# A change to a kernel

A Trainium2 kernel in raw Bass. Each change is traced through the code before it is run; then its result is given, and at the end why.

## The inputs

From the reference program:

~~~python
kernel_name = 'mk_adaln_ffn_d1_seqx_r2_412dc3'
~~~

The reference program's inputs, by name, type and shape:

~~~text
x: float32 [32, 128, 512]
itok_B_0_63: int32 [32]
L0_cond_W: float32 [64, 512, 512]
L0_cond_b: float32 [64, 512]
L0_ffn_w_gate: float32 [1536, 512]
L0_ffn_w_up: float32 [1536, 512]
L0_ffn_w_down: float32 [512, 1536]
~~~

## The kernel

This version passes the check below. Parts that the changes do not touch are left out, as marked.

~~~python
from contextlib import ExitStack
import concourse.bass as bass
from concourse import mybir
B, S, H = 32, 128, 512
CATS = 64
INNER = 1536
BLOCK = 32
P = 128
CHUNK = 512
CHUNKS = B * S // CHUNK
BPC = CHUNK // S
KH = H // P
NT = INNER // P
ROW = NT * CHUNK
PIECE_TILES = 3
PIECE = PIECE_TILES * CHUNK
Q = NT // PIECE_TILES
PIECES = Q * CHUNKS
WCOLS = INNER * H // P
WBLOCKS = WCOLS // BLOCK
TILE_BLOCKS = 512 // BLOCK
SLICES = 3
WSLICES = WCOLS // 512
BANKS = 6
PASS1 = (6, 5, 6, 5, 6, 6, 0, 0)
LEAD = 8
RING = 4
SPILLED = 19
KEPT = PIECES - SPILLED
AHEAD = 6
PASS2 = {5: (0, 0, 3, 4), 6: (4, 4, 4, 4), 7: (4, 4, 1, 0)}
MSLOTS = 4
ACT_MAG = 3
TURNED = 7
LOCAL = 4
LOADED = PIECES - LOCAL
UP_SLOTS = (5, 0, 1, 2, 3, 4, 6, 5, 0, 1, 2, 3, 4, 6, 5, 0, 1, 2, 3, 4, 6, 5, 0, 1, 2, 6, 3, 4)
EVEN_AT, ODD_AT = 21, 22
WARM = 11
ACT_QMAX = 32767.0
W_QMAX = 7.0
TINY = 1e-12
ROUND = 1.5 * 2.0 ** 23
ROUND32 = ROUND * 32
RMAX = bass.bass_isa.ReduceOp.max
def adaln_ffn(nc, x, cats, cond_w, cond_b, w_gate, w_up, w_down, out):
    f32, f16, i16 = mybir.dt.float32, mybir.dt.float16, mybir.dt.int16
    i32, u16, bf16 = mybir.dt.int32, mybir.dt.uint16, mybir.dt.bfloat16
    ALU, ACT, AX = mybir.AluOpType, mybir.ActivationFunctionType, mybir.AxisListType
    gate_dram = nc.dram_tensor("gate_scratch", (PIECES, P, PIECE), f32, kind="Internal").ap()
    up_dram = nc.dram_tensor("up_scratch", (PIECES, P, PIECE), f32, kind="Internal").ap()
    prod_dram = nc.dram_tensor("product_scratch", (SPILLED, P, PIECE), f32, kind="Internal").ap()
    ctx = ExitStack()
    with ctx:
        arena = ctx.enter_context(nc.sbuf_tensor("arena", [P, 207 * 1024], mybir.dt.uint8))
        base = nc.sbuf_base - 207 * 1024
        def place(name, offset, shape, dt):
            return nc.alloc_sbuf_tensor_at(name, [P] + shape, dt, offset=base + offset)
        K = 1024
        wt_gate = place("wt_gate", 0, [2, KH, INNER], f16)
        prod_ring = place("prod_ring", 0, [RING, PIECE], f32)
        prod_kept = place("prod_kept", 24 * K, [KEPT - 2 * RING, PIECE], f32)
        cond_head = place("cond_head", 24 * K, [CHUNKS - 1, KH, CHUNK], f32)
        xq_head = place("xq_head", 24 * K, [CHUNKS - 1, KH, 2, CHUNK], f16)
        bias_rows = place("bias_rows", 80 * K, [H], f32)
        onehot = place("onehot", 82 * K, [B], f32)
        xcode = place("xcode", 84 * K, [KH * CHUNK], i16)
        wd_tile = place("wd_tile", 88 * K, [INNER], f32)
        ramp = place("ramp", 94 * K, [32], f32)
        ramp_turned = place("ramp_turned", 94 * K + 128, [32], f32)
        code = place("code", 80 * K, [2, PIECE], i16)
        sigq = place("sigq", 86 * K, [PIECE], u16)
        cmag = place("cmag", 89 * K, [2, PIECE], i16)
        act_codes = place("act_codes", 0, [PIECES, PIECE], i16)
        wt_up = place("wt_up", 96 * K, [2, KH, INNER], f16)
        wt_down = place("wt_down", 120 * K, [2, NT, H], f16)
        w_ring = place("w_ring", 96 * K, [BPC, KH, H], f32)
        x_ring = place("x_ring", 128 * K, [BPC, H], f32)
        xt = place("xt", 136 * K, [2, KH, S], f32)
        R = 144 * K
        wf = place("wf", R, [WSLICES, 512], f32)
# ... lines 82 to 101 left out
        C = R + 56 * K
# ... lines 103 to 106 left out
        bias = place("bias", C + 5376, [B, KH], f32)
# ... lines 108 to 114 left out
        NS = 48
# ... lines 116 to 118 left out
        def cond_chunk_at(i):
            last = isinstance(i, int) and i == CHUNKS - 1
            return cond_last[:, 0:1, :, :] if last else cond_head[:, bass.ds(i, 1), :, :]
        def xq_at(i, part):
            last = isinstance(i, int) and i == CHUNKS - 1
            return xq_last[:, 0:1, :, part, :] if last else xq_head[:, bass.ds(i, 1), :, part, :]
        def act_piece(n):
            return act_codes[:, bass.ds(n, 1), :].rearrange("p a n -> p (a n)")
        def gate_piece(j):
            return (j + LEAD) % PIECES
        def product_at(j):
            if j >= PIECES - RING:
                return gate_ring[:, j % RING, :]
            return prod_ring[:, j % RING, :] if j < SPILLED + RING else prod_kept[:, j - SPILLED - RING, :]
        def back_slot(k):
            return (k + RING) % AHEAD
        def up_place(p):
            slot = UP_SLOTS[p]
            return up_ring[:, slot, :] if slot < AHEAD else up_extra[:, slot - AHEAD, :]
        def up_before(p):
            return max((i for i in range(p) if UP_SLOTS[i] == UP_SLOTS[p]), default=None)
        def up_count(p):
            return 16 * UP_SLOTS[:p + 1].count(UP_SLOTS[p])
        def max_piece(k):
            return (k + 2) % PIECES
        def load_of(k):
            return k if k < LOADED - 2 else k - LOCAL
        def max_of(p):
            return p if p < LOADED - 2 else p + LOCAL
        def up_again(q):
            return up_place(LOADED - 2 + q % 2)
        def gate_again(q):
            return (gate_odd if q % 2 else gate_even)[:, :]
        def o_slot(h, q):
            if h == 0:
                return o_even[:, q, :, :, :]
            return o_odd_head[:, q, :, :, :] if q < Q // 2 else o_odd_tail[:, q - Q // 2, :, :, :]
        def stored(n, side):
            return 16 * (PIECES // 2 * side + Q // 2 * (n // Q) + n % Q // 2 + 1)
        def mag_by_act(j):
            return j % ACT_MAG == 0
        def mags_to(j):
            return sum(mag_by_act(i) == mag_by_act(j) for i in range(j + 1))
        def due(count, at, of):
            return -(-(at + 1) * count // of) + -at * count // of
        names = iter(range(NS))
        def scalar_column():
            n = next(names)
            return scal[:, n:n + 1]
        psum = [ctx.enter_context(nc.psum_tensor(f"bank{n}", [P, CHUNK], f32)) for n in range(6)]
        wt_bank = ctx.enter_context(nc.psum_tensor("wt_bank", [P, 2, KH, P], f16))
        bias_bank = ctx.enter_context(nc.psum_tensor("bias_bank", [P, 512], f32))
        def up_bank(i, n):
            if isinstance(i, int) and i == 2 * CHUNKS - 1 and n >= BANKS:
                return bias_bank[:, :] if n % 2 else wt_bank[:, :, :, :].rearrange("p h k n -> p (h k n)").bitcast(f32)
            return psum[n % BANKS][:, :]
        def down_bank(h, r):
            if h == 0:
                return psum[r][:, :]
            if r < 2:
                return psum[BPC + r][:, :]
            if r == 2:
                return wt_bank[:, :, :, :].rearrange("p h k n -> p (h k n)").bitcast(f32)
            return bias_bank[:, :]
        TURN_BANKS = (wt_bank, bias_bank, psum[5], psum[4], psum[3], psum[2])
        def turn_bank(n):
            bank = TURN_BANKS[n if n < len(TURN_BANKS) else n % 2]
            if bank is wt_bank:
                return wt_bank[:, :, :, :]
            return bank[:, :].bitcast(f16).rearrange("p (h k n) -> p h k n", h=2, k=KH)
        def sem(name):
            return ctx.enter_context(nc.semaphore(name))
        idx_in, bias_in, wgate_in, wup_in = sem("idx_in"), sem("bias_in"), sem("wgate_in"), sem("wup_in")
        w_in = [sem(f"w_in{n}") for n in range(BPC)]
        x_in = [sem(f"x_in{n}") for n in range(BPC)]
        ident_made, kx_made = sem("ident_made"), sem("kx_made")
        onehot_made, bias_summed, bias_ready = sem("onehot_made"), sem("bias_summed"), sem("bias_ready")
        x_turned, x_copied = sem("x_turned"), sem("x_copied")
        cond_done, cond_copied = sem("cond_done"), sem("cond_copied")
        last_half_done, last_half_copied = sem("last_half_done"), sem("last_half_copied")
        w_scaled, w_rounded, w_stepped = sem("w_scaled"), sem("w_rounded"), sem("w_stepped")
        w_high, w_low = sem("w_high"), sem("w_low")
        w_turned, w_copied = sem("w_turned"), sem("w_copied")
        wt_ready = [sem(f"wt_ready{n}") for n in range(SLICES)]
        wscale_ready = sem("wscale_ready")
# ... lines 204 to 245 left out
        R_X, R_GATE, R_ACT, R_UP, R_PROD = 1, 2, 3, 4, 5
# ... lines 247 to 251 left out
        def piece_rows(dram, n):
            return dram[bass.ds(n, 1), :, :].rearrange("a p n -> (a p) n")
        def held(eng, value):
            if not isinstance(value, int):
                eng.compute_val(value)
            return value
        block = ctx.enter_context(nc.Block())
        @block.sync
        def _(sp):
            def load_x_batch(i, r, first):
                b = BPC * i + r
                if not first:
                    turned = held(sp, b - BPC + 1)
                    sp.wait_ge(idx_in, 16)
                    sp.wait_ge(x_turned, turned)
                sp.dma_start(x_ring[:, r, :],
                             x_flat[bass.ds(b, 1), :, :].rearrange("a s d -> (a s) d")).then_inc(x_in[r], 16)
            def load_w_batch(i, r, first):
                b = BPC * i + r
                cat = sp.value_load(cat_id[0:1, bass.ds(b, 1)], min_val=0, max_val=CATS - 1)
                sp.wait_ge(idx_in, 16)
                if not first:
                    sp.wait_ge(cond_done, b - BPC + 1)
                sp.dma_start(w_ring[:, r, :, :],
                             cond_w[bass.ds(cat, 1), :, :].rearrange("a (p k) h -> p (a k) h", k=KH))\
                    .then_inc(w_in[r], 16)
            sp.dma_start(cat_id[0:1, :], cats.rearrange("(a n) -> a n", a=1)).then_inc(idx_in, 16)
            for r in range(2):
                load_x_batch(0, r, True)
            sp.wait_ge(idx_in, 16)
            for r in range(BPC):
                load_w_batch(0, r, True)
                if r < BPC - 2:
                    load_x_batch(0, r + 2, True)
            def load_chunk(i, gate_parts):
                for r in range(BPC):
                    load_x_batch(i, r, False)
                    load_w_batch(i, r, False)
                    if r in gate_parts:
                        at = SLICES * gate_parts[r]
                        sp.dma_start(wf[:, at:at + SLICES, :], wg_view[:, at:at + SLICES, :]).then_inc(wgate_in, 16)
            load_chunk(1, {3: 0})
            load_chunk(2, {0: 1, 1: 2, 3: 3})
# ... lines 295 to 306 left out
            def load_gate(j):
                n = gate_piece(j)
                sp.wait_ge(stage_out[n % Q % 2], stored(n, 0))
                sp.dma_start(gate_ring[:, j % RING, :], piece_rows(gate_dram, n)).then_inc(gate_in[j % RING], 16)
            def store_product(j):
                sp.wait_ge(product_made, j + 1)
                sp.dma_start(piece_rows(prod_dram, j), prod_ring[:, j % RING, :]).then_inc(product_out[j % RING], 16)
# ... lines 314 to 328 left out
            def load_up(p):
                n, before = max_piece(max_of(p)), up_before(p)
                if p < AHEAD:
                    sp.wait_ge(act_made, PIECES - AHEAD + p + 1)
                elif before is not None:
                    sp.wait_ge(umag_made, max_of(before) + 1)
                else:
                    sp.wait_ge(tile_done, 2 * NT * CHUNKS)
                sp.wait_ge(stage_out[n % Q % 2], stored(n, 1))
                sp.dma_start(up_place(p), piece_rows(up_dram, n)).then_inc(up_in[UP_SLOTS[p]], 16)
            def load_gate_again(n, q):
                sp.dma_start(gate_again(q), piece_rows(gate_dram, n)).then_inc(gate_again_in[q % 2], 16)
            def load_again(n, q):
                sp.dma_start(up_again(q), piece_rows(up_dram, n)).then_inc(up_again_in[q % 2], 16)
                load_gate_again(n, q)
            def load_x(b, r):
                sp.dma_start(x_res[:, r % 2, :], x_flat[bass.ds(b, 1), :, :].rearrange("a s d -> (a s) d"))\
                    .then_inc(xres_in[r % 2], 16)
# ... lines 347 to 366 left out
            for n in range(Q + 1, 2 * Q + 1):
                sp.wait_ge(ucode_made, n + 1)
                sp.wait_ge(sgn_made, n + 1)
                load_again(n + 2, n)
            def finish_chunk(i, pairs_left, last):
                for r in range(BPC):
                    if r < pairs_left:
# ... lines 374 to 393 left out
        def _(pool):
            def over_partitions(which):
                pool.wait_ge(part_max, which + 1)
                nc.gpsimd.partition_all_reduce(am[which], pm[which], P, RMAX).then_inc(all_max, 1)
            for which in range(PROD + 1):
                over_partitions(which)
        @block.scalar
        def _(act):
            act.dma_start(cat_row[0:CATS, :], cats.rearrange("(a n) -> a n", a=1).to_broadcast([CATS, B]))\
                .then_inc(bias_in, 16)
            act.dma_start(bias_rows[0:CATS, :], cond_b).then_inc(bias_in, 16)
            def copy_xt(i, r, first):
                b = BPC * i + r
                act.wait_ge(x_turned, b + 1)
                if not first or r >= 2:
                    act.wait_ge(cond_done, b - 1)
                nc.scalar.activation(xt[:, r % 2, :, :], psum[4 + r % 2][:, :].rearrange("p (k s) -> p k s", k=KH),
                                     ACT.Copy).then_inc(x_copied, 1)
            def high_part(w, n, slot, used):
                act.wait_ge(w_stepped, WSLICES * w + n + 1)
                if used:
                    act.wait_ge(wt_ready[slot], used)
                nc.scalar.activation(wparts[:, bass.ds(slot, 1), 0, :].rearrange("p a c -> p (a c)"),
                                     wf[:, bass.ds(n, 1), :].rearrange("p a c -> p (a c)"),
                                     ACT.Copy, scale=w_mul[w]).then_inc(w_high, 1)
            def copy_wt(n):
                act.wait_ge(w_turned, n + 1)
                nc.scalar.activation(wt_gate[:, :, :, n * P:(n + 1) * P], turn_bank(n), ACT.Copy).then_inc(w_copied, 1)
            def turn_wt(w, it, j):
                n = WSLICES * w + SLICES * it + j
                act.wait_ge(w_low, n + 1)
                for h in range(2):
                    if w == 1:
                        dst = wt_up[:, h, :, bass.ds((SLICES * it + j) * P, P)]
                    else:
                        dst = wt_down[:, h, 4 * j:4 * j + 4, bass.ds(it * P, P)]
                    act.dma_start(dst, wparts[:, j, h, :], transpose=True).then_inc(wt_ready[j], 16)
            def cond_chunk(i, first, weights=None):
                for r in range(BPC):
                    copy_xt(i, r, first)
                    if weights == 1 and r == 1:
                        act.wait_ge(wscale_ready, 1)
                    if weights is not None and r >= weights:
                        high_part(0, BPC * (i - 4) + r - 1, BPC * (i - 4) + r - 1, 0)
# ... lines 438 to 447 left out
            for n in range(2):
                copy_wt(n)
            act.wait_ge(kx_made, 1)
            for k in range(1, KH):
                nc.scalar.activation(xcode[:, k * CHUNK:(k + 1) * CHUNK], cond_head[:, 0, k, :], ACT.Copy, scale=k_x)\
# ... lines 453 to 455 left out
            def copy_tile(i, n, first, dram, side):
                q, t = n // PIECE_TILES, NT * i + n
                done = 16 * (Q // 2) * i + 16 * (q // 2)
                if n % PIECE_TILES == 0 and (not first or q >= 2):
                    act.wait_ge(stage_out[q % 2], done)
                    act.wait_ge(piece_maxed, Q * i + q - 1)
                act.wait_ge(tile_done, t + 1)
# ... lines 463 to 495 left out
            def gate_code(j):
                act.wait_ge(scale_ready, R_GATE)
                act.wait_ge(gate_in[j % RING], 16 * (j // RING) + 16)
                if j >= 2:
                    act.wait_ge(sig_made, j - 1)
                    act.wait_ge(mag_scalar if mag_by_act(j - 2) else mag_vector, mags_to(j - 2))
                nc.scalar.activation(code[:, j % 2, :], gate_ring[:, j % RING, :], ACT.Copy, scale=k_g)\
                    .then_inc(code_made, 1)
            def sigmoid(j):
                act.wait_ge(code_made, j + 1)
                if j >= 2:
                    act.wait_ge(sigq_made, j - 1)
                nc.scalar.activation(sig[:, j % 2, :], code[:, j % 2, :], ACT.Sigmoid, scale=s_g)\
                    .then_inc(sig_made, 1)
            def code_magnitude(j):
                act.wait_ge(code_made, j + 1)
                if j >= 2:
                    act.wait_ge(product_made, j - 1)
                nc.scalar.activation(cmag[:, j % 2, :], code[:, j % 2, :], ACT.Abs).then_inc(mag_scalar, 1)
# ... lines 515 to 548 left out
            HEAD, TAIL = slice(0, CHUNK), slice(CHUNK, PIECE)
            def first_up_codes(cols, signs, codes):
                nc.scalar.activation(sgn[:, 0, cols], gate_again(0)[:, cols], ACT.Sign).then_inc(signs, 1)
                nc.scalar.activation(ocode[:, 0, cols], up_again(0)[:, cols], ACT.Copy, scale=k_u).then_inc(codes, 1)
            def up_codes(i, first):
                for q in range(1 if first else 0, Q):
                    act.wait_ge(gate_again_in[q % 2], 32 * i + (16 if q < 2 else 32))
                    if not first or q >= 2:
                        act.wait_ge(signed_made, Q * i + q - 1)
                    nc.scalar.activation(sgn[:, q % 2, :], gate_again(q), ACT.Sign).then_inc(sgn_made, 1)
                    if not first or q >= 2:
                        act.wait_ge(up_again_in[q % 2], 32 * i + (0 if q < 2 else 16))
                    if not first or q >= 2:
                        act.wait_ge(o_ready, Q * i + q - 1)
                    nc.scalar.activation(ocode[:, q % 2, :], up_again(q), ACT.Copy, scale=k_u)\
                        .then_inc(ucode_made, 1)
# ... lines 565 to 571 left out
            for k in range(PIECES - 2, PIECES):
                up_magnitude(k)
            first_up_codes(TAIL, sgn_made, ucode_made)
            act.wait_ge(umag_made, PIECES)
            up_codes(0, True)
            with act.Fori(1, CHUNKS) as i:
                up_codes(i, False)
        @block.tensor
        def _(pe):
            pe.wait_ge(ident_made, 1)
            def turn_x(i, r, first):
                b = BPC * i + r
                pe.wait_ge(x_in[r], 16 * i + 16)
                if not first or r >= 2:
                    pe.wait_ge(x_copied, b - 1)
                by_part = x_ring[:, r, :].rearrange("s (p k) -> s k p", k=KH)
                for k in range(KH):
                    mm = nc.tensor.transpose(psum[4 + r % 2][:, k * S:(k + 1) * S], by_part[:, k, :], ident32[:, :])
                mm.then_inc(x_turned, 1)
            def cond_matmul(i, r, first, last=False):
                b = BPC * i + r
                pe.wait_ge(x_copied, b + 1)
                pe.wait_ge(w_in[r], 16 * i + 16)
                if not first:
                    pe.wait_ge(cond_copied, b - BPC + 1)
                if last:
                    pe.wait_ge(cond_copied, B - BPC + 1)
                for m in range(KH):
                    bank = psum[0] if last and m < KH // 2 else psum[r]
                    for k in range(KH):
                        mm = nc.tensor.matmul(bank[:, m * S:(m + 1) * S], w_ring[:, r, k, m * P:(m + 1) * P],
                                              xt[:, r % 2, k, :], start=(k == 0), stop=(k == KH - 1))
                    if last and m == KH // 2 - 1:
                        mm.then_inc(last_half_done, 1)
                mm.then_inc(cond_done, 1)
            def turn_w(n):
                pe.wait_ge(w_low, n + 1)
                if n >= len(TURN_BANKS):
                    pe.wait_ge(w_copied, n - 5 if n < len(TURN_BANKS) + 2 else n - 1)
                elif TURN_BANKS[n] is psum[3]:
                    pe.wait_ge(cond_copied, B)
                elif TURN_BANKS[n] is psum[2]:
                    pe.wait_ge(cond_copied, B - 1)
                elif TURN_BANKS[n] is psum[4] or TURN_BANKS[n] is psum[5]:
                    pe.wait_ge(x_copied, B)
                for h in range(2):
                    for k in range(KH):
                        mm = nc.tensor.transpose(turn_bank(n)[:, h, k, :], wparts[:, n, h, k * P:(k + 1) * P], ident16[:, :])
                mm.then_inc(w_turned, 1)
            def cond_chunk(i, first, last):
                for r in range(BPC):
                    if r < BPC - 1:
                        turn_x(i, r + 1, first)
                    elif not last:
                        turn_x(i + 1, 0, False)
                    cond_matmul(i, r, first, last and r == BPC - 1)
            turn_x(0, 0, True)
            pe.wait_ge(onehot_made, 1)
            for m in range(KH):
                mm = nc.tensor.matmul(bias_bank[:, m * B:(m + 1) * B], bias_rows[0:CATS, m * P:(m + 1) * P],
                                      onehot[0:CATS, :], start=True, stop=True)
            mm.then_inc(bias_summed, 1)
            cond_chunk(0, True, False)
            with pe.Fori(1, CHUNKS - 1) as i:
                cond_chunk(i, False, False)
            cond_chunk(CHUNKS - 1, False, True)
            def tile_matmul(i, c, n, wt, first):
                t = NT * i + n
                bank = up_bank(i, n)
                if isinstance(i, int) and i == 2 * CHUNKS - 1 and n >= BANKS:
                    if n >= BANKS + 2:
                        pe.wait_ge(tile_copied, t - 1)
                elif not first or n >= BANKS:
                    pe.wait_ge(tile_copied, t - BANKS + 1)
                for k in range(KH):
# ... lines 647 to 652 left out
                    mm = nc.tensor.matmul(bank, w_lo, x_hi, start=False, stop=(k == KH - 1))
                mm.then_inc(tile_done, 1)
            def gate_chunk(i):
                first = isinstance(i, int) and i == 0
                if not first:
                    pe.wait_ge(xq_ready, KH + i)
                for n in range(NT):
                    if first:
                        pe.wait_ge(w_copied, max(n + 1, len(TURN_BANKS) if n >= 2 else 0))
                    tile_matmul(i, i, n, wt_gate, first)
                    if first and n < WSLICES - TURNED:
                        turn_w(TURNED + n)
            pe.wait_ge(ident_made, 2)
            for n in range(TURNED):
                turn_w(n)
# ... lines 668 to 678 left out
            def down_tile(h, q, r, t):
                k, bank = PIECE_TILES * q + t, down_bank(h, r)
                o_hi, o_lo = (o_slot(h, q)[:, part, t, r * P:(r + 1) * P] for part in range(2))
                nc.tensor.matmul(bank, o_hi, wt_down[:, 0, k, :], start=(k == 0), stop=False)
                nc.tensor.matmul(bank, o_hi, wt_down[:, 1, k, :], start=False, stop=False)
                return nc.tensor.matmul(bank, o_lo, wt_down[:, 0, k, :], start=False, stop=(k == NT - 1))
            def first_piece():
                for t in range(PIECE_TILES):
                    if t < PIECE_TILES - 1:
                        pe.wait_ge(third_ready, t + 1)
                    else:
                        pe.wait_ge(o_ready, 1)
                    for r in range(BPC):
                        mm = down_tile(0, 0, r, t)
                mm.then_inc(piece_used, 1)
            def down_quarter(i, h, q, first):
                pe.wait_ge(o_ready, Q * i + q + 1)
                for r in range(BPC):
                    if q == 0 and not first:
                        pe.wait_ge(y_made, BPC * (i - 2) + r + 1)
                    for t in range(PIECE_TILES):
                        mm = down_tile(h, q, r, t)
                    if q == Q - 1:
                        mm.then_inc(out_done, 1)
                if q < Q - 1:
                    mm.then_inc(piece_used, 1)
            for j in range(SLICES):
                pe.wait_ge(wt_ready[j], 64 * KH)
# ... lines 707 to 719 left out
                        down_quarter(2 * pair + h, h, q, False)
        @block.vector
        def _(dve):
            steps = [0]
            def link(ins):
                steps[0] += 1
                ins.then_inc(scalar_step, 1)
                dve.wait_ge(scalar_step, steps[0])
            V = nc.vector
            link(V.memset(ramp[:, 0:1], 0.0))
            link(V.memset(ident32[:, :], 0.0))
            for n in (1, 2, 4, 8, 16):
                link(V.tensor_scalar(ramp[:, n:2 * n], ramp[:, 0:n], float(n), None, ALU.add))
            link(V.transpose(ramp_turned[:, :], ramp[:, :]))
            for g in range(P // 32):
                mine = slice(32 * g, 32 * g + 32)
                done = V.tensor_scalar(ident32[mine, mine], ramp[mine, :], ramp_turned[mine, 0:1], None, ALU.is_equal)
                if g < P // 32 - 1:
                    link(done)
            done.then_inc(ident_made, 1)
            dve.wait_ge(ident_made, 1)
            for g in range(CATS // 32):
                mine = slice(32 * g, 32 * g + 32)
                link(V.tensor_scalar(part_f[mine, :], ramp_turned[mine, 0:1], 32.0 * g, None, ALU.add))
            V.tensor_copy(ident16[:, :], ident32[:, :]).then_inc(ident_made, 1)
            dve.wait_ge(bias_in, 32)
            link(V.tensor_copy(cat_f[0:CATS, :], cat_row[0:CATS, :]))
            V.tensor_scalar(onehot[0:CATS, :], cat_f[0:CATS, :], part_f[0:CATS, 0:1], None,
                            ALU.is_equal).then_inc(onehot_made, 1)
            def weight_steps(w, which):
                link(V.tensor_scalar(wstep[:, w, :], wstep[:, w, :], 1.0 / W_QMAX, TINY, ALU.mult, ALU.max))
                link(V.reciprocal(wrecip[:, w, :], wstep[:, w, :]))
                V.tensor_reduce(pm[which], wstep[:, w, :], AX.X, ALU.max).then_inc(part_max, 1)
            def weight_scale(w, which):
                dve.wait_ge(all_max, which + 1)
                mul_i, div_i, e_i = (a.bitcast(i32) for a in (w_mul[w], w_div[w], tmp[1]))
                link(V.tensor_scalar(tmp[0], am[which], W_QMAX, None, ALU.mult))
                link(V.tensor_scalar(e_i, tmp[0].bitcast(i32), 23, None, ALU.logical_shift_right))
                link(V.tensor_scalar(tmp[2].bitcast(i32), e_i, -1.0, 268.0, ALU.mult, ALU.add))
                link(V.tensor_scalar(mul_i, tmp[2].bitcast(i32), 23, None, ALU.logical_shift_left))
                link(V.tensor_scalar(tmp[2].bitcast(i32), e_i, 14.0, None, ALU.subtract))
                steps[0] += 1
                V.tensor_scalar(div_i, tmp[2].bitcast(i32), 23, None, ALU.logical_shift_left).then_inc(scalar_step, 1)
                dve.wait_ge(scalar_step, steps[0])
                V.tensor_copy(tmp[0], am[which]).then_inc(wscale_ready, 1)
            def blocks(a, w, n):
                return a[:, w, bass.ds(n * TILE_BLOCKS, TILE_BLOCKS)].unsqueeze(2).to_broadcast([P, TILE_BLOCKS, BLOCK])
            def quantise_slice(w, n):
                count = WSLICES * w + n + 1
                flat = wf[:, bass.ds(n, 1), :].rearrange("p a c -> p (a c)")
                by_block = wf[:, bass.ds(n, 1), :].rearrange("p a (g e) -> p (a g) e", e=BLOCK)
                V.tensor_tensor(by_block, by_block, blocks(wrecip, w, n), ALU.mult).then_inc(w_scaled, 1)
                dve.wait_ge(w_scaled, count)
                V.tensor_scalar(flat, flat, ROUND, ROUND, ALU.add, ALU.subtract).then_inc(w_rounded, 1)
                dve.wait_ge(w_rounded, count)
                V.tensor_tensor(by_block, by_block, blocks(wstep, w, n), ALU.mult).then_inc(w_stepped, 1)
            def low_part(w, n, slot):
                dve.wait_ge(w_high, WSLICES * w + n + 1)
                dve.wait_ge(w_stepped, WSLICES * w + n + 1)
                high, low = (wparts[:, bass.ds(slot, 1), h, :].rearrange("p a c -> p (a c)") for h in range(2))
                V.scalar_tensor_tensor(out=low, in0=wf[:, bass.ds(n, 1), :].rearrange("p a c -> p (a c)"),
                                       scalar=w_mul[w], in1=high, op0=ALU.mult, op1=ALU.subtract).then_inc(w_low, 1)
            def add_bias(i, r):
                b = BPC * i + r
                dve.wait_ge(cond_done, b + 1)
                V.tensor_tensor(cond_chunk_at(i)[:, :, :, r * S:(r + 1) * S].rearrange("p a k s -> p (a k) s"),
                                psum[r][:, :].rearrange("p (k s) -> p k s", k=KH),
                                bias[:, bass.ds(b, 1), :].rearrange("p a k -> p (a k)").unsqueeze(2).to_broadcast([P, KH, S]),
                                ALU.add).then_inc(cond_copied, 1)
            def cond_chunk(i, weights=None, between=None):
                for r in range(BPC):
                    if weights is not None:
                        n = BPC * (i - 4) + r
                        quantise_slice(0, n)
                        if r >= weights:
                            low_part(0, n - 2, n - 2)
                    add_bias(i, r)
                    if between:
                        between(r)
                dve.wait_ge(cond_copied, BPC * i + BPC)
                V.tensor_reduce(cond_max[:, bass.ds(i, 1)],
                                cond_chunk_at(i).rearrange("p a k s -> p (a k s)"),
                                AX.X, ALU.max, apply_absolute_value=True)
            dve.wait_ge(bias_summed, 1)
            link(V.tensor_copy(bias[:, :, :], bias_bank[:, 0:KH * B].rearrange("p (k b) -> p b k", k=KH)))
            cond_chunk(0)
            def gate_blocks(m):
                dve.wait_ge(wgate_in, 16 * m + 16)
                part = WBLOCKS // KH
                V.tensor_reduce(wstep[:, 0, m * part:(m + 1) * part],
                                wf[:, SLICES * m:SLICES * (m + 1), :].rearrange("p n (g e) -> p (n g) e", e=BLOCK),
                                AX.X, ALU.max, apply_absolute_value=True).then_inc(wblocks_maxed, 1)
            def in_chunk_3(r):
                if r < 3:
                    gate_blocks(r + 1)
                if r == 2:
                    dve.wait_ge(wblocks_maxed, KH)
                    weight_steps(0, WG)
                if r == 3:
                    weight_scale(0, WG)
# ... lines 820 to 823 left out
            with dve.Fori(5, CHUNKS - 1) as i:
                cond_chunk(i, 0)
            def last_max(at, cols, ks=slice(0, KH)):
                link(V.tensor_reduce(cond_max[:, at:at + 1], cond_last[:, 0, ks, cols], AX.XY, ALU.max,
                                     apply_absolute_value=True))
            old = (BPC - 1) * S
            for r in range(BPC - 1):
                if r < 2:
                    low_part(0, WSLICES - 2 + r, WSLICES - 2 + r)
                add_bias(CHUNKS - 1, r)
            dve.wait_ge(cond_copied, B - 1)
            last_max(CHUNKS - 1, slice(0, old))
            for half in range(2):
# ... lines 837 to 839 left out
                else:
                    dve.wait_ge(cond_done, B)
                V.tensor_tensor(cond_last[:, 0, ks, old:CHUNK],
                                psum[half * (BPC - 1)][:, ks.start * S:ks.stop * S].rearrange("p (k s) -> p k s", s=S),
                                bias[:, B - 1, ks].unsqueeze(2).to_broadcast([P, KH // 2, S]),
                                ALU.add).then_inc(cond_copied if half else last_half_copied, 1)
                if half == 0:
                    dve.wait_ge(last_half_copied, 1)
                else:
                    dve.wait_ge(cond_copied, B)
                last_max(CHUNKS + half, slice(old, CHUNK), ks)
            V.tensor_reduce(pm[COND], cond_max[:, :], AX.X, ALU.max).then_inc(part_max, 1)
            dve.wait_ge(all_max, COND + 1)
            link(V.tensor_scalar(s_x, am[COND], 1.0 / ACT_QMAX, TINY, ALU.mult, ALU.max))
            V.reciprocal(k_x, s_x).then_inc(kx_made, 1)
            dve.wait_ge(kx_made, 1)
            def split_codes(i, k=None):
                ks = slice(0, KH) if k is None else slice(k, k + 1)
                code = xcode[:, ks.start * CHUNK:ks.stop * CHUNK].rearrange("p (k s) -> p k s", s=CHUNK)
                count = KH + i if k is None else k + 1
                high, low = (xq_at(i, h)[:, :, ks, :].rearrange("p a k s -> p (a k) s") for h in range(2))
                V.tensor_scalar(high, code, ROUND32, ROUND32, ALU.add, ALU.subtract).then_inc(xhigh_made, 1)
                dve.wait_ge(xhigh_made, count)
                V.tensor_tensor(low, code, high, ALU.subtract).then_inc(xq_ready, 1)
                dve.wait_ge(xq_ready, count)
            def x_codes(i):
                whole = cond_chunk_at(i).rearrange("p a k s -> p (a k s)")
                V.tensor_scalar(xcode[:, :], whole, k_x, None, ALU.mult).then_inc(xcode_made, 1)
                dve.wait_ge(xcode_made, i + 1)
                split_codes(i)
            def piece_max(i, q, side):
                dve.wait_ge(tile_copied, NT * (CHUNKS * side + i) + PIECE_TILES * (q + 1))
                V.tensor_reduce(tile_max[:, side, bass.ds(Q * i + q, 1)], stage[:, q % 2, :, :].rearrange("p t c -> p (t c)"),
                                AX.X, ALU.max, apply_absolute_value=True).then_inc(piece_maxed, 1)
            def last_piece_max(side):
                for n, (a, b) in enumerate(((0, PIECE_TILES - 1), (PIECE_TILES - 1, PIECE_TILES))):
                    if n and side:
                        dve.wait_ge(tile_done, 2 * NT * CHUNKS)
                        part = up_bank(2 * CHUNKS - 1, NT - 1)
                    else:
                        dve.wait_ge(tile_copied, NT * CHUNKS * (side + 1) - PIECE_TILES + b)
                        part = stage[:, 1, a:b, :].rearrange("p t c -> p (t c)")
                    V.tensor_reduce(tile_max[:, side, PIECES - 1 + n:PIECES + n], part,
                                    AX.X, ALU.max, apply_absolute_value=True)\
                        .then_inc(piece_maxed if n else part_maxed, 1)
            def down_blocks(i):
                dve.wait_ge(wdown_tile_in, 16 * i + 16)
                V.tensor_reduce(wstep[:, 2, bass.ds(i * (WBLOCKS // KH), WBLOCKS // KH)],
                                wd_tile[:, :].rearrange("p (g e) -> p g e", e=BLOCK),
                                AX.X, ALU.max, apply_absolute_value=True).then_inc(wdown_maxed, 1)
            def gate_chunk(i, w):
                it = i if w == 1 else i - 4
# ... lines 892 to 904 left out
            def late_chunk(i, w, which):
# ... lines 906 to 919 left out
                if w == 1:
                    down_blocks(i)
            V.tensor_scalar(xcode[:, 0:CHUNK], cond_head[:, 0, 0, :], k_x, None, ALU.mult).then_inc(xcode_made, 1)
            dve.wait_ge(xcode_made, 1)
            for k in range(KH):
# ... lines 925 to 944 left out
            def step_from_max(which, values, unit, step, factor, meanwhile=None):
                V.tensor_reduce(pm[which], values, AX.X, ALU.max).then_inc(part_max, 1)
                if meanwhile:
                    meanwhile()
                dve.wait_ge(all_max, which + 1)
                link(V.tensor_scalar(step, am[which], per_code, TINY, ALU.mult, ALU.max))
                link(V.reciprocal(tmp[1], step))
                V.tensor_scalar(factor, tmp[1], unit, None, ALU.mult).then_inc(scale_ready, 1)
# ... lines 953 to 961 left out
            def code_magnitude(j):
                dve.wait_ge(code_made, j + 1)
                if j >= 2:
                    dve.wait_ge(product_made, j - 1)
                V.tensor_scalar(cmag[:, j % 2, :], code[:, j % 2, :], -1.0, None, ALU.mult).then_inc(neg_made, 1)
                dve.wait_ge(neg_made, mags_to(j))
                V.tensor_tensor(cmag[:, j % 2, :], code[:, j % 2, :], cmag[:, j % 2, :], ALU.max).then_inc(mag_vector, 1)
# ... lines 969 to 1031 left out
            def product_max(k):
                dve.wait_ge(umag_made, k + 1)
                if k >= 2:
                    dve.wait_ge(max_used, k - 1)
                V.tensor_tensor_reduce(junk[:, k % 2, :], act_piece(max_piece(k)), umag[:, k % MSLOTS, :], 1.0, 0.0,
                                       ALU.mult, ALU.max, o_max[:, k:k + 1]).then_inc(max_used, 1)
# ... lines 1038 to 1042 left out
            def signed_up(i, q):
                dve.wait_ge(ucode_made, Q * i + q + 1)
                dve.wait_ge(sgn_made, Q * i + q + 1)
                V.tensor_tensor(ocode[:, q % 2, :], ocode[:, q % 2, :], sgn[:, q % 2, :], ALU.mult).then_inc(signed_made, 1)
            def signed_third(t):
                cols = slice(t * CHUNK, (t + 1) * CHUNK)
                if t < 2:
                    dve.wait_ge(ucode_made if t else head_codes, 1)
                    dve.wait_ge(sgn_made if t else head_signs, 1)
                V.tensor_tensor(ocode[:, 0, cols], ocode[:, 0, cols], sgn[:, 0, cols], ALU.mult)\
                    .then_inc(signed_made if t == PIECE_TILES - 1 else third_signed, 1)
            step_from_max(PROD, o_max[:, :], c_o, s_o, k_o, lambda: signed_third(0))
            dve.wait_ge(scale_ready, R_PROD)
            def first_codes():
                for t in range(PIECE_TILES):
                    cols, last = slice(t * CHUNK, (t + 1) * CHUNK), t == PIECE_TILES - 1
                    high, low = (o_slot(0, 0)[:, part, t, :] for part in range(2))
                    if t:
                        signed_third(t)
                    dve.wait_ge(signed_made if last else third_signed, 1 if last else t + 1)
                    V.scalar_tensor_tensor(out=ocode[:, 0, cols], in0=act_codes[:, 0, cols], scalar=k_o,
                                           in1=ocode[:, 0, cols], op0=ALU.mult, op1=ALU.mult)\
                        .then_inc(prod_used if last else third_coded, 1)
                    dve.wait_ge(prod_used if last else third_coded, 1 if last else t + 1)
                    V.tensor_scalar(high, ocode[:, 0, cols], ROUND32, ROUND32, ALU.add, ALU.subtract)\
                        .then_inc(ohigh_made if last else third_high, 1)
                    dve.wait_ge(ohigh_made if last else third_high, 1 if last else t + 1)
                    V.tensor_tensor(low, ocode[:, 0, cols], high, ALU.subtract)\
                        .then_inc(o_ready if last else third_ready, 1)
                signed_up(0, 1)
                V.tensor_scalar(k_y, s_o, w_div[2], None, ALU.mult).then_inc(ky_made, 1)
            def product_codes(i, q, h, first, last=False):
                n = Q * i + q
                high, low = (o_slot(h, q)[:, part, :, :].rearrange("p t c -> p (t c)") for part in range(2))
# ... lines 1077 to 1093 left out
            def finish_tile(i, r, h, first):
                dve.wait_ge(out_done, BPC * i + r + 1)
                dve.wait_ge(xres_in[r % 2], 32 * i + (16 if r < 2 else 32))
                if not first or r >= 2:
                    dve.wait_ge(y_out_done[r % 2], 32 * i + (0 if r < 2 else 16))
                V.scalar_tensor_tensor(out=y_out[:, r % 2, :], in0=down_bank(h, r), scalar=k_y, in1=x_res[:, r % 2, :],
                                       op0=ALU.mult, op1=ALU.add).then_inc(y_made, 1)
            for h in range(2):
                for q in range(Q):
# ... lines 1103 to 1108 left out
            dve.wait_ge(ky_made, 1)
            def down_pair(pair, first, last):
                for h in range(2):
                    i = 2 * pair + h
                    for q in range(Q):
                        product_codes(i, q, h, False, last and h == 1)
                        finish_tile(i - 2, q, h, first and h == 0)
# ... lines 1116 to 1122 left out
_INS = ['x', 'itok_B_0_63', 'L0_cond_W', 'L0_cond_b', 'L0_ffn_w_gate', 'L0_ffn_w_up', 'L0_ffn_w_down']
_OUTS = [((B, S, H), 'float32')]
def kernel(**inputs):
# ... lines 1126 to 1131 left out
    for name in _INS:
        a = _np.ascontiguousarray(inputs[name])
        arrays[f"in_{name}_dram"] = a
        args.append(nc.dram_tensor(f"in_{name}_dram", a.shape, _mybir.dt.from_np(a.dtype), kind="ExternalInput").ap())
    for i, (shape, dtype) in enumerate(_OUTS):
        dt = _mybir.dt.from_np(_np.dtype(dtype))
        args.append(nc.dram_tensor(f"out_{i}_dram", shape, dt, kind="ExternalOutput").ap())
# ... lines 1139 to 1143 left out
~~~

## The check

Each version is built for the chip and then run in the instruction-level simulator with its race detector on. The run must end, and the outputs must be finite and agree with the reference within bounds. A version can fail by a data race, a semaphore race, a deadlock, NaN or inf, wrong values, a read of memory that it has not written, or a refusal by the build. The simulator fills memory that was never written with NaN and refuses most reads of bytes that still belong to an earlier tile.

## Change 1, to the kernel above

~~~diff
--- before.py
+++ after.py
@@ -32,6 +32,7 @@
 MSLOTS = 4
 ACT_MAG = 3
 TURNED = 7
+HALVED = 2
 LOCAL = 4
 LOADED = PIECES - LOCAL
 UP_SLOTS = (5, 0, 1, 2, 3, 4, 6, 5, 0, 1, 2, 3, 4, 6, 5, 0, 1, 2, 3, 4, 6, 5, 0, 1, 2, 6, 3, 4)
@@ -68,6 +69,7 @@
         wd_tile = place("wd_tile", 88 * K, [INNER], f32)
         ramp = place("ramp", 94 * K, [32], f32)
         ramp_turned = place("ramp_turned", 94 * K + 128, [32], f32)
+        spare = place("spare", 95 * K, [CHUNK], f16)
         code = place("code", 80 * K, [2, PIECE], i16)
         sigq = place("sigq", 86 * K, [PIECE], u16)
         cmag = place("cmag", 89 * K, [2, PIECE], i16)
@@ -172,6 +174,9 @@
             if isinstance(i, int) and i == 2 * CHUNKS - 1 and n >= BANKS:
                 return bias_bank[:, :] if n % 2 else wt_bank[:, :, :, :].rearrange("p h k n -> p (h k n)").bitcast(f32)
             return psum[n % BANKS][:, :]
+        wt_bank32 = wt_bank[:, :, :, :].rearrange("p h k n -> p (h k n)").bitcast(f32)
+        def half_bank(r, m):
+            return ((psum[0], psum[2], psum[3], wt_bank32), (psum[1], bias_bank, psum[0], wt_bank32))[r][m]
         def down_bank(h, r):
             if h == 0:
                 return psum[r][:, :]
@@ -190,8 +195,10 @@
             return ctx.enter_context(nc.semaphore(name))
         idx_in, bias_in, wgate_in, wup_in = sem("idx_in"), sem("bias_in"), sem("wgate_in"), sem("wup_in")
         w_in = [sem(f"w_in{n}") for n in range(BPC)]
+        w_head_in = [sem(f"w_head_in{n}") for n in range(HALVED)]
+        halves_copied = sem("halves_copied")
         x_in = [sem(f"x_in{n}") for n in range(BPC)]
-        ident_made, kx_made = sem("ident_made"), sem("kx_made")
+        ident_made, kx_made, spare_made = sem("ident_made"), sem("kx_made"), sem("spare_made")
         onehot_made, bias_summed, bias_ready = sem("onehot_made"), sem("bias_summed"), sem("bias_ready")
         x_turned, x_copied = sem("x_turned"), sem("x_copied")
         cond_done, cond_copied = sem("cond_done"), sem("cond_copied")
@@ -272,17 +279,20 @@
                 sp.wait_ge(idx_in, 16)
                 if not first:
                     sp.wait_ge(cond_done, b - BPC + 1)
-                sp.dma_start(w_ring[:, r, :, :],
-                             cond_w[bass.ds(cat, 1), :, :].rearrange("a (p k) h -> p (a k) h", k=KH))\
-                    .then_inc(w_in[r], 16)
+                rows = cond_w[bass.ds(cat, 1), :, :].rearrange("a (p k) h -> p (a k) h", k=KH)
+                if first and r < HALVED:
+                    sp.dma_start(w_ring[:, r, 0:KH // 2, :], rows[:, 0:KH // 2, :]).then_inc(w_head_in[r], 16)
+                    sp.dma_start(w_ring[:, r, KH // 2:KH, :], rows[:, KH // 2:KH, :]).then_inc(w_in[r], 16)
+                else:
+                    sp.dma_start(w_ring[:, r, :, :], rows).then_inc(w_in[r], 16)
             sp.dma_start(cat_id[0:1, :], cats.rearrange("(a n) -> a n", a=1)).then_inc(idx_in, 16)
             for r in range(2):
                 load_x_batch(0, r, True)
             sp.wait_ge(idx_in, 16)
             for r in range(BPC):
                 load_w_batch(0, r, True)
-                if r < BPC - 2:
-                    load_x_batch(0, r + 2, True)
+                if 1 <= r < BPC - 1:
+                    load_x_batch(0, r + 1, True)
             def load_chunk(i, gate_parts):
                 for r in range(BPC):
                     load_x_batch(i, r, False)
@@ -578,6 +588,11 @@
                 up_codes(i, False)
         @block.tensor
         def _(pe):
+            def spare_matmuls(count):
+                for _ in range(count):
+                    nc.tensor.matmul(psum[1][:, :], spare[:, 0:P], spare[:, :], start=True, stop=True)
+            pe.wait_ge(spare_made, 1)
+            spare_matmuls(8)
             pe.wait_ge(ident_made, 1)
             def turn_x(i, r, first):
                 b = BPC * i + r
@@ -588,7 +603,7 @@
                 for k in range(KH):
                     mm = nc.tensor.transpose(psum[4 + r % 2][:, k * S:(k + 1) * S], by_part[:, k, :], ident32[:, :])
                 mm.then_inc(x_turned, 1)
-            def cond_matmul(i, r, first, last=False):
+            def cond_matmul(i, r, first, last=False, between=None):
                 b = BPC * i + r
                 pe.wait_ge(x_copied, b + 1)
                 pe.wait_ge(w_in[r], 16 * i + 16)
@@ -603,6 +618,23 @@
                                               xt[:, r % 2, k, :], start=(k == 0), stop=(k == KH - 1))
                     if last and m == KH // 2 - 1:
                         mm.then_inc(last_half_done, 1)
+                    if between and m == KH // 2 - 1:
+                        between()
+                mm.then_inc(cond_done, 1)
+            def cond_halves(r, between):
+                pe.wait_ge(x_copied, r + 1)
+                for ks in (range(KH // 2), range(KH // 2, KH)):
+                    if ks.start and between:
+                        between()
+                    pe.wait_ge(w_in[r] if ks.start else w_head_in[r], 16)
+                    for m in range(KH):
+                        if r and m == 1:
+                            pe.wait_ge(bias_ready, 1)
+                        if r and m == 2:
+                            pe.wait_ge(halves_copied, 1)
+                        for k in ks:
+                            mm = nc.tensor.matmul(half_bank(r, m)[:, m * S:(m + 1) * S], w_ring[:, r, k, m * P:(m + 1) * P],
+                                                  xt[:, r % 2, k, :], start=(k == 0), stop=(k == KH - 1))
                 mm.then_inc(cond_done, 1)
             def turn_w(n):
                 pe.wait_ge(w_low, n + 1)
@@ -618,6 +650,18 @@
                     for k in range(KH):
                         mm = nc.tensor.transpose(turn_bank(n)[:, h, k, :], wparts[:, n, h, k * P:(k + 1) * P], ident16[:, :])
                 mm.then_inc(w_turned, 1)
+            def sum_bias_and_turn():
+                pe.wait_ge(onehot_made, 1)
+                for m in range(KH):
+                    mm = nc.tensor.matmul(bias_bank[:, m * B:(m + 1) * B], bias_rows[0:CATS, m * P:(m + 1) * P],
+                                          onehot[0:CATS, :], start=True, stop=True)
+                mm.then_inc(bias_summed, 1)
+                turn_x(0, 1, True)
+            def first_cond_chunk():
+                cond_halves(0, sum_bias_and_turn)
+                cond_halves(1, lambda: turn_x(0, 2, True))
+                cond_matmul(0, 2, True, False, lambda: turn_x(0, 3, True))
+                cond_matmul(0, 3, True, False, lambda: turn_x(1, 0, False))
             def cond_chunk(i, first, last):
                 for r in range(BPC):
                     if r < BPC - 1:
@@ -626,12 +670,9 @@
                         turn_x(i + 1, 0, False)
                     cond_matmul(i, r, first, last and r == BPC - 1)
             turn_x(0, 0, True)
-            pe.wait_ge(onehot_made, 1)
-            for m in range(KH):
-                mm = nc.tensor.matmul(bias_bank[:, m * B:(m + 1) * B], bias_rows[0:CATS, m * P:(m + 1) * P],
-                                      onehot[0:CATS, :], start=True, stop=True)
-            mm.then_inc(bias_summed, 1)
-            cond_chunk(0, True, False)
+            spare_matmuls(5)
+            first_cond_chunk()
+            pe.wait_ge(cond_copied, HALVED)
             with pe.Fori(1, CHUNKS - 1) as i:
                 cond_chunk(i, False, False)
             cond_chunk(CHUNKS - 1, False, True)
@@ -726,6 +767,7 @@
                 ins.then_inc(scalar_step, 1)
                 dve.wait_ge(scalar_step, steps[0])
             V = nc.vector
+            V.memset(spare[:, :], 0.0).then_inc(spare_made, 1)
             link(V.memset(ramp[:, 0:1], 0.0))
             link(V.memset(ident32[:, :], 0.0))
             for n in (1, 2, 4, 8, 16):
@@ -782,6 +824,14 @@
             def add_bias(i, r):
                 b = BPC * i + r
                 dve.wait_ge(cond_done, b + 1)
+                if isinstance(i, int) and b < HALVED:
+                    for m in (0, 3, 1, 2):
+                        done = V.tensor_scalar(cond_head[:, 0, m, r * S:(r + 1) * S], half_bank(r, m)[:, m * S:(m + 1) * S],
+                                               bias[:, b, m:m + 1], None, ALU.add)
+                        if m == 3:
+                            done.then_inc(halves_copied, 1)
+                    done.then_inc(cond_copied, 1)
+                    return
                 V.tensor_tensor(cond_chunk_at(i)[:, :, :, r * S:(r + 1) * S].rearrange("p a k s -> p (a k) s"),
                                 psum[r][:, :].rearrange("p (k s) -> p k s", k=KH),
                                 bias[:, bass.ds(b, 1), :].rearrange("p a k -> p (a k)").unsqueeze(2).to_broadcast([P, KH, S]),
@@ -801,7 +851,8 @@
                                 cond_chunk_at(i).rearrange("p a k s -> p (a k s)"),
                                 AX.X, ALU.max, apply_absolute_value=True)
             dve.wait_ge(bias_summed, 1)
-            link(V.tensor_copy(bias[:, :, :], bias_bank[:, 0:KH * B].rearrange("p (k b) -> p b k", k=KH)))
+            V.tensor_copy(bias[:, :, :], bias_bank[:, 0:KH * B].rearrange("p (k b) -> p b k", k=KH)).then_inc(bias_ready, 1)
+            dve.wait_ge(bias_ready, 1)
             cond_chunk(0)
             def gate_blocks(m):
                 dve.wait_ge(wgate_in, 16 * m + 16)
~~~

### Trace

1. The hunks, in order.
- `HALVED = 2` is a new constant.
- `spare` is a new f16 [512] buffer at 95 K.
- `wt_bank32` and `half_bank(r, m)` name banks. Row 0 is psum[0], psum[2], psum[3], wt_bank. Row 1 is psum[1], bias_bank, psum[0], wt_bank.
- New semaphores are `w_head_in[0..1]`, `halves_copied` and `spare_made`.
- The sync queue splits the weight loads of batches 0 and 1 in two, and moves the loads of x2 and x3 later.
- The tensor queue gains 8 spare matmuls, then 5 more, into psum[1].
- `cond_matmul` gains a `between` hook.
- `cond_halves`, `sum_bias_and_turn` and `first_cond_chunk` replace the bias sum and `cond_chunk(0, True, False)`. A wait on `cond_copied` for 2 precedes the Fori.
- The vector queue gains a memset of `spare`, a split `add_bias` for b < 2, and `bias_ready` in place of a link.

2. Is `spare` clear of its neighbours, and written before it is read? It covers 95 K to 96 K (512 × 2 = 1024 bytes). `ramp_turned` ends at 94 K + 256. `cmag` is 2 × 1536 × 2 = 6 K from 89 K, so it ends at 95 K. `wt_up` and `w_ring` start at 96 K. The last slot of `act_codes` (32 × 3 K) covers it, but much later. The memset increments `spare_made`, and the tensor queue waits for 1 before its first spare matmul. The operands are f16 from SBUF with a 512-column fp32 output in one bank, which is legal. The writer closes this.

3. Do the split loads cover the weights? For r = 0, k 0..1 raises `w_head_in[0]` to 16 and k 2..3 raises `w_in[0]` to 16. Each has its own semaphore, so neither count can be filled by the other. `cond_halves` waits for the head before k 0..1 and for `w_in[r]` before k 2..3. In chunk 1, `w_in[0]` must reach 32, matching 16*i + 16. Batches 2 and 3 use the whole load.

4. Are all x batches still loaded? x0 and x1 come before the loop. Then r = 1 loads x2 and r = 2 loads x3. The order is w0, w1, x2, w2, x3, w3, with no waits among them except idx_in, already met.

5. Can the first chunk deadlock? The tensor queue does turn_x(0,0), the first half of batch 0, the bias sum (`bias_summed` = 1), turn_x(0,1), and the second half (`cond_done` = 1). The vector queue copies the bias after `bias_summed` and sets `bias_ready` = 1. It then waits for `cond_done` 1 and reads batch 0. Batch 1 on the tensor queue waits for `bias_ready` at m = 1 and `halves_copied` 1 at m = 2. Both depend only on earlier tensor work. turn_x(0,2) needs `x_copied` 1, turn_x(0,3) needs 2, turn_x(1,0) needs 3. The load of x4 waits for `x_turned` 1. No cycle forms.

6. Are the accumulation groups safe within their banks? The Trainium skill's PSUM page says a first matmul clears written bits over the whole bank for its quadrants. In batch 0 the four open groups m = 0..3 sit in four different banks. The bias sum, issued between halves, uses bias_bank, which row 0 does not use. turn_x(0,1) uses psum[5]. In batch 1 the open groups sit in psum[1], bias_bank, psum[0] and wt_bank, and turn_x(0,2) uses psum[4]. No open group loses its bits.

7. Does batch 1 overwrite what the vector queue still reads of batch 0? The reads run `for m in (0, 3, 1, 2)`: psum[0], wt_bank, psum[2], psum[3]. The m == 3 instruction increments `halves_copied`. Batch 1 writes psum[0] and wt_bank only after that count is 1, so the m = 0 and m = 3 reads are done. psum[1] had only spare output, from the same engine. bias_bank is guarded by `bias_ready`. Batch 1 is clean.

8. Does batch 2 overwrite what is still read? `cond_matmul(0, 2, True, False, ...)` takes `bank = psum[r]`, that is psum[2], all 512 columns. The batch 0 read of m = 1 is psum[2][:, 128:256], issued after the m = 3 instruction that gives `halves_copied` = 1. The waits in this call ahead of its first matmul are `x_copied` for 3 and `w_in[2]` for 16. The wait on `cond_copied` is under `if not first`, and first is True, so it is skipped. `last` is False.

9. Does some indirect path order that read? `x_copied` = 3 comes from `copy_xt(0, 2)`, which waits for `x_turned` 3 and `cond_done` 1, both raised by the tensor engine. `w_in[2]` comes from a load whose first form has no wait on compute. Within `cond_halves(1, ...)` the waits are `x_copied` 2, the weights, `bias_ready` 1 and `halves_copied` 1, besides those of turn_x(0,2), which are `x_in[2]` 16 and `x_copied` 1. The second increment of `halves_copied`, from batch 1, is not required by any of them. The newest vector event that the tensor queue has acquired is therefore the m = 3 instruction, before the psum[2] read. Nothing orders the read before the write. Batch 1's matmuls take time in between, but that is a delay and not an order.

10. The same question for batch 3: `cond_matmul(0, 3, True, ...)` writes psum[3], which batch 0's m = 2 read uses at columns 256:384. Its waits ahead of its first matmul are `x_copied` 4 and `w_in[3]` 16. `copy_xt(0, 3)` waits for `cond_done` 2, again a tensor event. The new `pe.wait_ge(cond_copied, HALVED)` would cover both reads, but it stands after `first_cond_chunk()`. This access is unordered too. Before the change, psum[2] and psum[3] had no reader ahead of these writes.

11. Remaining places. After the wait for `cond_copied` 2, psum[0] (row 1, m = 2) is safe for b = 4, and psum[1] for b = 5. The vector reads of `bias` follow the `bias_ready` wait. The scalar operand bias[:, b, m:m+1] is a [P,1] fp32 column, with one PSUM tensor input, and is legal. The chunk maximum waits for `cond_copied` 4, one increment per batch. The mid-body hook in `cond_matmul(0, 2)` turns into psum[5] after `x_copied` 2, which covers the copy of batch 1.

12. Weighing: values would likely be right on an ordinary schedule, since the vector reads are short and batch 1 is long. The missing order on psum[2], met first, and on psum[3] after it, holds on every schedule as a matter of semaphores. The race detector is forecast to report the tensor write to psum[2] in batch 2 against the vector read of batch 0. The remaining doubt is whether the detector judges by order or by actual overlap.

Verdict before the run: it fails with a data race (chance of passing: 17 in 100).

### Result

The version failed with a data race.

~~~text
PsumBankConflict: PSUM bank conflict (core 0): PE WRITE(bank2) and the earlier DVE READ(bank2) both use PSUM bank 2, partitions 0-31, and nothing orders them: the earlier instruction is DVE instruction #22 and engine PE is only synchronized with DVE instructions through #21.
Prior Instruction I-4571 : DVE TensorScalarPtr out=[dt.float32@cond_head_52_set+512:[[14336, 128], [1, 128]]] in=[dt.float32@bank2_set+128:[[512, 128], [1, 128]], dt.float32@bias_95_set+1:[[128, 128], [1, 1]]] op0=AluOpType.add reverse0=False op1=AluOpType.bypass reverse1=False apply_transpose=False is_tensor_scalar_addr=False is_scalar_tensor_tensor=False is_tensor_tensor_scan=False negate_second_output=False 
Current Instruction I-2503 :  PE Matmult wait:S[w_in2]>=16 out=[dt.float32@bank2_set:[[512, 128], [1, 128]]] in=[dt.float32@xt_69_set:[[1024, 128], [1, 128]], dt.float32@w_ring_67_set+4096:[[8192, 128], [1, 128]]] start_tensor_calc=True stop_tensor_calc=False tile_size=(128, 128) tile_position=(0, 0) 
~~~

## Trying a fix

Steps 8 to 10 found this fault. The current write I-2503, waiting on w_in2, is batch 2 in bank2; the prior read I-4571 at bank2 offset 128 is batch 0's m = 1, instruction #22, while PE knows DVE only through #21, the m = 3 read.

~~~diff
--- before.py
+++ after.py
@@ -661,4 +661,5 @@
                 cond_halves(0, sum_bias_and_turn)
                 cond_halves(1, lambda: turn_x(0, 2, True))
+                pe.wait_ge(cond_copied, 1)
                 cond_matmul(0, 2, True, False, lambda: turn_x(0, 3, True))
                 cond_matmul(0, 3, True, False, lambda: turn_x(1, 0, False))
~~~

The first `cond_copied` increment sits on batch 0's last read, m = 2, so a count of 1 covers m = 1 and m = 2 before psum[2] and then psum[3] are written. Batch 1's increment follows it on the same queue, so the count is not racy. It needs only `cond_done` 1 and the bias, both earlier, so no cycle forms. A later fault hidden by this one, such as a conflict in left-out lines, is the remaining risk. Chance of passing: 90 in 100.

The patched version passed the check.

The pass confirms that the one added wait orders the bank conflict away in the simulator; the patched version was not run on a chip. It cures the fault: a count of 1 covers the reads of both `psum[2]` and `psum[3]`, so batch 3 needs no wait of its own. It gives up only the freedom of batch 2's matmuls to start beside batch 0's last two reads. The split of the change stays whole.

## Why change 1 failed

An engine's write to a PSUM bank has to be ordered after another engine's earlier reads of that bank in the same 32-partition quadrants; here both cover all 128 partitions. This comes from the message and the Trainium skill's PSUM page, where such a collision gives wrong data. Before the change each batch of chunk 0 accumulated its product only in its own `psum[r]`, so the skipped `if not first` wait was harmless. On a chip a hit is likely rare, since batch 1's remaining matmuls come first, but nothing excludes it.

The trace in hindsight. The forecast was right. Steps 8 and 9 decided it, and they hold. Step 10's second conflict, on `psum[3]`, is not named by the message; the patched version does not have it, because the m = 2 read itself raises `cond_copied` to 1. The doubt in step 12 is settled: the message argues from missing synchronization. The pass of the patched version agrees with steps 5 to 7 and 11, for the simulator only. The verdict did not rest on left-out lines.

To carry over. When a change spreads one batch's accumulation over several PSUM banks and signals part-way through their evacuation, check for every later writer of each bank that the waits ahead of it, its own or those it inherits through another engine, cover the last read of that bank in the quadrants it writes, especially where a `first` flag skips the usual wait.
